# A change to a kernel

A Trainium2 kernel in raw Bass. Each change is traced through the code before it is run; then its result is given, and at the end why.

## The inputs

From the reference program:

~~~python
kernel_name = 'mk_xattn_ffn_d2_seqx_r8_9faff1'
~~~

The reference program's inputs, by name, type and shape:

~~~text
x: float32 [4, 256, 256]
ctx_512: float32 [4, 256, 64]
L0_xattn_Wq: float32 [64, 64]
L0_xattn_Wk: float32 [64, 64]
L0_xattn_gamma_raw: float32 []
L0_ffn_gate_w: float32 [1024, 256]
L0_ffn_up_w: float32 [1024, 256]
L0_ffn_down_w: float32 [256, 1024]
L1_xattn_Wq: float32 [2048, 256]
L1_xattn_w_kc_q: float32 [16, 128, 192]
L1_xattn_w_kc_kv: float32 [16, 128, 64]
L1_xattn_W_qr: float32 [16, 192, 64]
L1_xattn_W_kr: float32 [16, 64, 64]
L1_xattn_Wo: float32 [256, 2048]
L1_ffn_weight: float32 [256, 256]
L1_ffn_scale: float32 [256]
L1_ffn_expert_masks: float32 [32, 256, 256]
L1_ffn_router_w: float32 [32, 256]
~~~

## The kernel

This version passes the check below. Parts that the changes do not touch are left out, as marked.

~~~python
from contextlib import ExitStack
import numpy as np
import concourse.bass as bass
from concourse import mybir
P = 128
F32 = mybir.dt.float32
F16 = mybir.dt.float16
F8 = mybir.dt.float8e4
U32 = mybir.dt.uint32
ALU = mybir.AluOpType
ACT = mybir.ActivationFunctionType
AX_X = mybir.AxisListType.X
B, S, D = 4, 256, 256
T = S // P
C = D // P
DC = 64
TOPK = int(S * 0.3)
ROUNDS = (TOPK + 7) // 8
I = 1024
BLK = 32
H, HK, DQ, R = 16, 128, 192, 64
PAIRS = H // 2
J = 2 * DQ // P
E = 32
EC = 2
NEC = E // EC
EF = 4
EPS = 1e-5
FP8_MAX = 448.0
EXP_BITS = 0x7F800000
ROUND4 = 1.5 * 2.0 ** 20
MIN_NORMAL = 2.0 ** -6
ROUND_INT = 1.5 * 2.0 ** 23
class Count:
    def __init__(self, sem, per_batch, setup=0):
        self.sem, self.per_batch, self.setup = sem, per_batch, setup
    def at(self, b, k):
        return b * self.per_batch + self.setup + k
class Bank:
    def __init__(self, tensor, filled, drained):
        self.tensor, self.filled, self.drained, self.turn = tensor, filled, drained, {}
    def free(self, key):
        return self.turn[key]
    def done(self, key):
        return self.turn[key] + 1
# ... lines 46 to 93 left out
BESIDE = {
# ... lines 95 to 101 left out
FILLS = T * E // EF
# ... lines 103 to 119 left out
def build(nc, x, ctx_nat, ctx_t, adj_wq, adj_wk, gamma, gate_w, up_w, down_w, att_wq, kc_q, kc_kv,
# ... lines 121 to 123 left out
    with ctx:
        def sb(name, cols, dt=F32, parts=P):
            return ctx.enter_context(nc.sbuf_tensor(name, [parts, cols], dt))
        def count(name, per_batch, setup=0):
            return Count(ctx.enter_context(nc.semaphore(name)), per_batch, setup)
        def bank(name, cols):
            return Bank(ctx.enter_context(nc.psum_tensor(name, [P, cols], F32)),
                        ctx.enter_context(nc.semaphore(name + "_filled")),
                        ctx.enter_context(nc.semaphore(name + "_drained")))
        def v3(ap, n):
            return ap.rearrange("p (a b) -> p a b", a=n)
        wA = sb("wA", C * H * DQ)
        wM = sb("wM", 2 * PAIRS * J * P)
        wF = sb("wF", PAIRS * D)
        wG = sb("wG", C * I)
        wU = sb("wU", C * I)
        wD = sb("wD", (I // P) * D)
        wE = sb("wE", C * E * D, F8)
# ... lines 142 to 166 left out
        ffn = sb("ffn", 6144)
# ... lines 168 to 175 left out
        reg = sb("reg", 11264)
        at = [0]
        def part(cols):
            at[0] += cols
            return reg[:, at[0] - cols:at[0]]
        cxn = part(T * DC)
        kvns = [part(T * 3 * DC) for _ in range(2)]
        kvt = part(2 * S)
        xT = part(C * S)
        qcs = part(2 * J * S)
        qkT = part(S)
        attn = [part(4 * S) for _ in range(2)]
        attT = part(4 * S)
        cT = part(PAIRS * S)
        x3 = part(T * D)
        xnat = part(C * S)
        kvtmp = part(T * DC * 2)
# ... lines 193 to 205 left out
        raw_kv = reg[:, 6144:6144 + H * DC]
        raw_kr = reg[:, 7168:7168 + H * 2 * DC]
        raw_wq = wM[:, 0:H * D]
        raw_wo = wE[:, :].bitcast(F32)
        nat = [wU[:, :], wD[:, :], reg[:, 9216:11264]]
        wmag = [ffn[:, 0:2048], masks[:, :], reg[:, 3072:5120]]
        wscale = [wsc[:, 0:64], wsc[:, 64:128]]
        QB = bank("qb", 1024)
        SC = bank("sc", 1024)
        QC = bank("qc", 512)
        TP = bank("tp", 512)
        GA = bank("ga", 512)
        UA = bank("ua", 512)
        by_name = {"QB": QB, "SC": SC, "QC": QC, "TP": TP, "GA": GA, "UA": UA}
        order = tensor_order()
        for step in order:
            for name in banks_of(*step):
                turns = by_name[name].turn
                turns[step] = len(turns)
        def bank_of(*step):
            return by_name[banks_of(*step)[0]]
        ld_x, ld_cxt, ld_cxn = (count(n, 16) for n in ("ld_x", "ld_cxt", "ld_cxn"))
# ... lines 228 to 232 left out
        ld_tab = count("ld_tab", 0, 16 * 7)
        ld_moe = count("ld_moe", 0, 16)
        ld_mask = [count(f"ld_mask{i}", 0) for i in range(2)]
        stored = count("stored", 16)
        half_ready = count("half_ready", 0, 1)
        kr_zero = count("kr_zero", 0, 1)
        m_zero = count("m_zero", 0, 1)
        kv_zero = count("kv_zero", 0, 1)
        gam_t = count("gam_t", 0, 1)
        gam_ready = count("gam_ready", 0, 2)
        w0 = [0, 7, 15, 22]
        w_step = count("w_step", 0, w0[-1])
        w_rounded = count("w_rounded", 0, 2)
        w_ready = count("w_ready", 0, 3)
# ... lines 247 to 259 left out
        q_step = count("q_step", 8 * 3)
        hq_ready = count("hq_ready", 3)
        thg_ready = count("thg_ready", 4)
        xn3_ready = count("xn3_ready", T)
        kv_step = count("kv_step", 4)
        kv_ready = count("kv_ready", 1)
        qc_ready = count("qc_ready", PAIRS)
        nmax_ready = count("nmax_ready", PAIRS)
        exp_done = count("exp_done", 3 * PAIRS)
        rsum_ready = count("rsum_ready", PAIRS)
        attn_ready = count("attn_ready", PAIRS)
        xn4_ready = count("xn4_ready", T)
        xhi_ready = count("xhi_ready", 1)
# ... lines 273 to 282 left out
        def ln_small(i):
            o = 24 * i
            st = small[:, o:o + 12].rearrange("p (t s) -> p t s", t=T)
            mv = small[:, o + 12:o + 16].rearrange("p (t s) -> p t s", t=T)
            return st, mv, small[:, o + 16:o + 18], small[:, o + 18:o + 20], small[:, o + 20:o + 22], small[:, o + 22:o + 24]
        @block.sync
        def _(sp):
            def load_a(b):
                sp.wait_ge(y2_ready.sem, y2_ready.at(b, 0))
                sp.dma_start(v3(xb[:, :], T), x[b].rearrange("(t p) d -> p t d", p=P)).then_inc(ld_x.sem, 16)
                if b >= 1:
                    sp.wait_ge(GA.filled, GA.done(("adjacency", b - 1)))
                sp.dma_start(cxt[:, :], ctx_t[b]).then_inc(ld_cxt.sem, 16)
            def load_b(b):
                if b == 0:
                    sp.wait_ge(SC.filled, SC.done(("fold_q", H // 2 - 1)))
                else:
                    sp.wait_ge(kv_ready.sem, kv_ready.at(b, 0))
                sp.dma_start(v3(cxn, T), ctx_nat[b].rearrange("(t p) d -> p t d", p=P)).then_inc(ld_cxn.sem, 16)
# ... lines 302 to 335 left out
        def _(pe):
            def mm(dst, lhsT, rhs, start=True, stop=True, check=True):
                return nc.tensor.matmul(dst, lhsT, rhs, start=start, stop=stop, skip_group_check=not check)
            def turn(dst, src):
                return nc.tensor.transpose(dst, src, idn[:, :])
            def fold_q(n):
                k = bank_of("fold_q", n)
                if n == 0:
                    pe.wait_ge(ld_fold_q.sem, 32)
                pe.wait_ge(k.drained, k.free(("fold_q", n)))
                for c in range(C):
                    for hh in range(2):
                        h = 2 * n + hh
                        last = mm(k.tensor[:, c * 512 + hh * DQ:c * 512 + (hh + 1) * DQ],
                                  raw_wq[:, h * D + c * P:h * D + (c + 1) * P], raw_q[:, h * DQ:(h + 1) * DQ])
                last.then_inc(k.filled, 1)
            def fold_k(n):
                j, half = divmod(n, 2)
                k = bank_of("fold_k", n)
                if n == 0:
                    pe.wait_ge(ld_fold_k.sem, 48)
                pe.wait_ge(k.drained, k.free(("fold_k", n)))
                for a in range(4):
                    o = k.tensor[:, a * P:(a + 1) * P]
                    parts = {0: ((0, 0, 0, P),), 1: ((0, 0, P, 64), (1, 64, 0, 64)), 2: ((1, 0, DC, P),)}[j]
                    for hh, lo, q0, w in parts:
                        h = 2 * (4 * half + a) + hh
                        last = mm(o[lo:lo + w, :], raw_qr[:, h * DQ + q0:h * DQ + q0 + w], raw_kr[:, h * P:(h + 1) * P])
                last.then_inc(k.filled, 1)
            def fold_o(n):
                k = bank_of("fold_o", n)
                if n == 0:
                    pe.wait_ge(ld_fold_o.sem, 32)
                pe.wait_ge(k.drained, k.free(("fold_o", n)))
                for pp in range(2):
                    for hh in range(2):
                        h = 4 * n + 2 * pp + hh
                        last = mm(k.tensor[hh * 64:(hh + 1) * 64, pp * D:(pp + 1) * D],
                                  raw_kv[:, h * DC:(h + 1) * DC], raw_wo[:, h * D:(h + 1) * D])
                last.then_inc(k.filled, 1)
# ... lines 376 to 388 left out
            def adjacency(b):
                key = ("adjacency", b)
                if b == 0:
                    pe.wait_ge(ld_adj.sem, 64)
                pe.wait_ge(ld_cxt.sem, ld_cxt.at(b, 16))
                pe.wait_ge(GA.drained, GA.free(key))
                mm(GA.tensor[0:DC, 0:S], awq[:, :], cxt[:, :])
                mm(GA.tensor[0:DC, S:2 * S], awk[:, :], cxt[:, :]).then_inc(GA.filled, 1)
                pe.wait_ge(GA.drained, GA.done(key))
                pe.wait_ge(UA.drained, UA.free(key))
                for t in range(T):
                    last = mm(UA.tensor[:, t * S:(t + 1) * S], qk0[:, t * P:(t + 1) * P], qk0[:, S:2 * S])
                last.then_inc(UA.filled, 1)
            def adjacency_turn(b):
                pe.wait_ge(am_ready.sem, am_ready.at(b, T))
                pe.wait_ge(GA.drained, GA.free(("adjacency_turn", b)))
                for r in range(T):
                    for c in range(T):
                        last = turn(GA.tensor[:, r * S + c * P:r * S + (c + 1) * P], am[:, c * S + r * P:c * S + (r + 1) * P])
                last.then_inc(GA.filled, 1)
            def ffn_in(b):
                pe.wait_ge(hq_ready.sem, hq_ready.at(b, 1))
                pe.wait_ge(UA.drained, UA.free(("ffn_in", b)))
                for c in range(C):
                    for t in range(T):
                        last = turn(UA.tensor[:, c * S + t * P:c * S + (t + 1) * P], hq[:, t * D + c * P:t * D + (c + 1) * P])
                last.then_inc(UA.filled, 1)
# ... lines 416 to 428 left out
            def hidden_turn(b, t):
                key = ("hidden_turn", b, t)
                pe.wait_ge(hq_ready.sem, hq_ready.at(b, 2 + t))
                for k, j0 in ((GA, 0), (UA, 4)):
                    pe.wait_ge(k.drained, k.free(key))
                    for j in range(4):
                        last = turn(k.tensor[:, j * P:(j + 1) * P], hq[:, (j0 + j) * P:(j0 + j + 1) * P])
                    last.then_inc(k.filled, 1)
            def ffn_down(b, t):
                pe.wait_ge(GA.drained, GA.free(("ffn_down", b, t)))
                if b == 0 and t == 0:
                    pe.wait_ge(UA.drained, UA.done(("turn_w", 2, 3)))
                pe.wait_ge(UA.drained, UA.done(("hidden_turn", b, t)))
                for j in range(I // P):
                    last = mm(GA.tensor[:, 0:D], hqT[:, j * P:(j + 1) * P], wD[:, j * D:(j + 1) * D], j == 0, j == I // P - 1)
                last.then_inc(GA.filled, 1)
            def keys_turn(b):
                kvn = kvns[b % 2]
                pe.wait_ge(kv_ready.sem, kv_ready.at(b, 1))
                pe.wait_ge(TP.drained, TP.free(("keys_turn", b)))
                for g in range(2):
                    for t in range(T):
                        o = t * 3 * DC + g * DC
                        last = turn(TP.tensor[:, g * S + t * P:g * S + (t + 1) * P], kvn[:, o:o + P])
                last.then_inc(TP.filled, 1)
            def turn_x(key, ready):
                b = key[1]
                pe.wait_ge(ready.sem, ready.at(b, T))
                pe.wait_ge(TP.drained, TP.free(key))
                for c in range(C):
                    for t in range(T):
                        last = turn(TP.tensor[:, c * S + t * P:c * S + (t + 1) * P], xnat[:, t * D + c * P:t * D + (c + 1) * P])
                last.then_inc(TP.filled, 1)
            def x_turn(b):
                turn_x(("x_turn", b), xn3_ready)
            def moe_turn(b):
                turn_x(("moe_turn", b), xn4_ready)
            def project_tile(p, j):
                for c in range(C):
                    w = c * H * DQ + (J * p + j) * P
                    last = mm(QB.tensor[:, j * S:(j + 1) * S], wA[:, w:w + P], xT[:, c * S:(c + 1) * S], c == 0, c == C - 1)
                return last
            def project_first(b, p):
                if p == 0:
                    pe.wait_ge(TP.drained, TP.done(("x_turn", b)))
                pe.wait_ge(QB.drained, QB.free(("project", b, p)))
                project_tile(p, 0)
            def project(b, p):
                for j in range(1, J):
                    last = project_tile(p, j)
                last.then_inc(QB.filled, 1)
            def to_keys(b, p):
                pe.wait_ge(QB.drained, QB.done(("project", b, p)))
                pe.wait_ge(QC.drained, QC.free(("to_keys", b, p)))
                o = QC.tensor
                def w(g, j):
                    m0 = ((g * PAIRS + p) * J + j) * P
                    return wM[:, m0:m0 + P]
                def q(g, j):
                    return qcs[:, (g * J + j) * S:(g * J + j + 1) * S]
                mm(o[:, 0:S], w(0, 1), q(0, 1), True, False, check=False)
                mm(o[:, 0:S], w(1, 1), q(1, 1), False, False, check=False)
                for g in range(2):
                    mm(o[0:DC, 0:S], w(g, 0)[:, 0:DC], q(g, 0), False, False, check=False)
                    last = mm(o[DC:P, 0:S], w(g, 2)[:, DC:P], q(g, 2), False, g == 1, check=False)
                last.then_inc(QC.filled, 1)
            def scores(b, p):
                pe.wait_ge(QC.drained, QC.done(("to_keys", b, p)))
                pe.wait_ge(SC.drained, SC.free(("scores", b, p)))
                for hh in range(2):
                    for t in range(T):
                        o = (2 * hh + t) * S
                        last = mm(SC.tensor[:, o:o + S], qkT[:, t * P:(t + 1) * P], kvt[:, hh * S:(hh + 1) * S])
                last.then_inc(SC.filled, 1)
            def attn_turn(b, p, hh):
                pe.wait_ge(attn_ready.sem, attn_ready.at(b, p + 1))
                pe.wait_ge(TP.drained, TP.free(("attn_turn", b, p, hh)))
                for c in range(T):
                    for t in range(T):
                        last = turn(TP.tensor[:, c * S + t * P:c * S + (t + 1) * P],
                                    attn[p % 2][:, (2 * hh + t) * S + c * P:(2 * hh + t) * S + (c + 1) * P])
                last.then_inc(TP.filled, 1)
            def context(b, p):
                kvn = kvns[b % 2]
                pe.wait_ge(TP.drained, TP.done(("attn_turn", b, p, 1)))
                pe.wait_ge(QB.drained, QB.free(("context", b, p)))
                for hh in range(2):
                    for c in range(T):
                        last = mm(QB.tensor[DC * hh:DC * (hh + 1), 0:S], kvn[:, c * 3 * DC:c * 3 * DC + DC],
                                  attT[:, (2 * hh + c) * S:(2 * hh + c + 1) * S], c == 0, c == T - 1)
                last.then_inc(QB.filled, 1)
            def att_out(b):
                pe.wait_ge(QB.drained, QB.done(("context", b, PAIRS - 1)))
                pe.wait_ge(QC.drained, QC.free(("att_out", b)))
                for t in range(T):
                    for p in range(PAIRS):
                        last = mm(QC.tensor[:, t * D:(t + 1) * D], cT[:, p * S + t * P:p * S + (t + 1) * P],
                                  wF[:, p * D:(p + 1) * D], p == 0, p == PAIRS - 1)
                last.then_inc(QC.filled, 1)
            def logits(b):
                pe.wait_ge(TP.drained, TP.done(("moe_turn", b)))
                pe.wait_ge(QC.drained, QC.free(("logits", b)))
                for t in range(T):
                    for c in range(C):
                        last = mm(QC.tensor[:, t * E:(t + 1) * E], x4T[:, c * S + t * P:c * S + (t + 1) * P],
                                  rtr[:, c * E:(c + 1) * E], c == 0, c == C - 1)
                last.then_inc(QC.filled, 1)
            def expert(b, f):
                q, t = divmod(f, T)
# ... lines 538 to 556 left out
        def _(act):
            def drain(bank, key, dst, src):
                act.wait_ge(bank.filled, bank.done(key))
                nc.scalar.copy(dst, src).then_inc(bank.drained, 1)
            def fold_q(n):
                k = bank_of("fold_q", n)
                drain(k, ("fold_q", n), v3(wA[:, :], C)[:, :, n * 384:(n + 1) * 384], v3(k.tensor[:, :], 2)[:, :, 0:384])
            def fold_k(n):
                j, half = divmod(n, 2)
                k = bank_of("fold_k", n)
                act.wait_ge(k.filled, k.done(("fold_k", n)))
                src = k.tensor[:, :].rearrange("p (a g d) -> p g a d", a=4, g=2)
                dst = wM[:, :].rearrange("p (g a j m) -> p g a j m", g=2, a=PAIRS, j=J)[:, :, 4 * half:4 * half + 4, j, :]
                for lo, hi, col in {0: ((0, P, 0),), 1: ((0, 64, 0), (64, P, DC)), 2: ((0, P, DC),)}[j]:
                    for g in range(2):
                        last = nc.scalar.copy(dst[lo:hi, g, :, col:col + DC], src[lo:hi, g])
                last.then_inc(k.drained, 1)
            def fold_o(n):
                k = bank_of("fold_o", n)
                drain(k, ("fold_o", n), wF[:, n * 512:(n + 1) * 512], k.tensor[:, 0:512])
            def turn_w(m, n):
                k = bank_of("turn_w", m, n)
                drain(k, ("turn_w", m, n), (wG, wU, wD)[m][:, n * 512:(n + 1) * 512], k.tensor[:, :])
            def norm(b, i, dst, src, ready):
                _, _, r, nb, a1, b1 = ln_small(i)
                scale, bias = (a1, b1) if i == 0 else (r, nb)
                act.wait_ge(ln_ready[i].sem, ln_ready[i].at(b, ln_ready[i].per_batch))
                for t in range(T):
                    nc.scalar.activation(dst[:, t * D:(t + 1) * D], src[:, t * D:(t + 1) * D], ACT.Identity,
                                         bias=bias[:, t:t + 1], scale=scale[:, t:t + 1]).then_inc(ready.sem, 1)
            def adjacency(b):
                drain(GA, ("adjacency", b), qk0[:, :], GA.tensor[0:DC, :])
            def adjacency_tanh(b):
                act.wait_ge(UA.drained, UA.done(("adjacency", b)))
                nc.scalar.activation(th[:, :], sim[:, :], ACT.Tanh, scale=1.0 / 32).then_inc(th_ready.sem, 1)
            def ffn_in(b):
                drain(UA, ("ffn_in", b), xqT, UA.tensor[:, :])
            def ffn_up(b, u):
                act.wait_ge(GA.filled, GA.done(("ffn_up", b, u)))
                act.wait_ge(UA.drained, UA.free(("ffn_up", b, u)))
                nc.scalar.activation(sg[:, :], GA.tensor[:, :], ACT.Tanh, scale=0.5).then_inc(thg_ready.sem, 1)
            def hidden_turn(b, t):
                drain(GA, ("hidden_turn", b, t), hqT[:, 0:512], GA.tensor[:, :])
                drain(UA, ("hidden_turn", b, t), hqT[:, 512:1024], UA.tensor[:, :])
            def keys_turn(b):
                drain(TP, ("keys_turn", b), kvt, TP.tensor[:, :])
            def x_turn(b):
                drain(TP, ("x_turn", b), xT, TP.tensor[:, :])
            def to_keys(b, p):
                drain(QC, ("to_keys", b, p), qkT, QC.tensor[:, 0:S])
            def attn_turn(b, p, hh):
                drain(TP, ("attn_turn", b, p, hh), attT[:, hh * 512:(hh + 1) * 512], TP.tensor[:, :])
            def softmax(b, p):
                act.wait_ge(nmax_ready.sem, nmax_ready.at(b, p + 1))
                for k in range(4):
                    o = 4 * (p % 2) + k
                    nc.scalar.activation(attn[p % 2][:, k * S:(k + 1) * S], SC.tensor[:, k * S:(k + 1) * S], ACT.Exp,
                                         bias=nmax[:, o:o + 1], accum_out=ssum[:, o:o + 1])\
                        .then_inc(exp_done.sem if k < 3 else SC.drained, 1)
            def context(b, p):
                if b >= 1:
                    act.wait_ge(QC.filled, QC.done(("att_out", b - 1)))
                drain(QB, ("context", b, p), cT[:, p * S:(p + 1) * S], QB.tensor[:, 0:S])
            def moe_turn(b):
                if b == 0:
                    act.wait_ge(mask_used.sem, NEC)
                drain(TP, ("moe_turn", b), x4T, TP.tensor[:, :])
                act.wait_ge(TP.drained, TP.done(("moe_turn", b)))
                nc.scalar.copy(xhi[:, :], x4T).then_inc(xhi_ready.sem, 1)
            def route_exp(b):
                act.wait_ge(rt_step.sem, rt_step.at(b, 2))
                nc.scalar.activation(ex, df, ACT.Exp).then_inc(ex_done.sem, 1)
            def expert(b, m):
                key = ("expert", b, T * m)
                k = bank_of(*key)
                if m == 0:
                    act.wait_ge(rt_step.sem, rt_step.at(b, 7))
                    if b >= 1:
                        act.wait_ge(stored.sem, stored.at(b, 0))
                act.wait_ge(k.filled, k.done(key))
                for half in range(2):
                    n = 2 * m + half
                    if n > 0 and summed.at(b, max(n - 2, 0)) > 0:
                        act.wait_ge(summed.sem, summed.at(b, max(n - 2, 0)))
                    for i in range(2):
                        e = EF * m + 2 * half + i
                        dst = acc[:, 0, i] if n == 0 else scaled[half][:, i * D:(i + 1) * D]
                        nc.scalar.activation(dst, k.tensor[:, (2 * half + i) * D:(2 * half + i + 1) * D], ACT.Copy,
                                             scale=selw[:, 0, e:e + 1])\
                            .then_inc(k.drained if 2 * half + i == EF - 1 else scaled_step.sem, 1)
            def moe_norm(b):
                act.wait_ge(QC.drained, QC.done(("att_out", b)))
                norm(b, 3, xnat, x3, xn4_ready)
            act.wait_ge(ld_adj.sem, 64)
            nc.scalar.activation(gam[:, 1:2], gam[:, 0:1], ACT.Tanh, scale=0.5).then_inc(gam_t.sem, 1)
            adjacency(0)
            adjacency_tanh(0)
            for n in range(H // 2):
                fold_q(n)
            norm(0, 0, y2, xb, y2_ready)
            act.wait_ge(m_zero.sem, 1)
            for n in range(2 * J):
                fold_k(n)
            for n in range(4):
                fold_o(n)
            for n in range(4):
                turn_w(0, n)
# ... lines 664 to 719 left out
        def _(dve):
            def quantise(step, q0, free, f0, src, dst, mag, scale, blocks, part=None):
                def blk(ap):
                    return v3(ap, blocks)
# ... lines 724 to 744 left out
            def round_off(b, n, dst, mag):
                dve.wait_ge(q_step.sem, q_step.at(b, 8 * n + 7))
                nc.vector.tensor_tensor(dst, dst, mag, ALU.subtract).then_inc(q_step.sem, 1)
            def quantise_w(m):
                if m == 2:
                    dve.wait_ge(QC.filled, QC.done(("fold_k", 2 * J - 1)))
                quantise(w_step, w0[m], w_ready, m - 1, nat[m], nat[m], wmag[m], wscale[m % 2], 64)
                if m == 1:
                    dve.wait_ge(w_step.sem, w0[m] + 7)
                    nc.vector.tensor_tensor(nat[m], nat[m], wmag[m], ALU.subtract).then_inc(w_step.sem, 1)
            def quantise_in(b):
                quantise(q_step, q_step.at(b, 0), hq_ready, hq_ready.at(b, 0), xn, qy[:, 0:512], qm[:, 0:512], qsc[:, 0:16], 16)
                round_off(b, 0, qy[:, 0:512], qm[:, 0:512])
            def quantise_hidden(b, t, part=None):
                n = 1 + t
                quantise(q_step, q_step.at(b, 8 * n), hq_ready, hq_ready.at(b, n), hid, qy, qm, qsc[:, 0:32], 32, part)
                if part != 0:
                    round_off(b, n, qy, qm)
            def stats(b, i, src):
                st, mv = ln_small(i)[:2]
                for t in range(T):
                    nc.vector.bn_stats(st[:, t, :], src[:, t * D:(t + 1) * D]).then_inc(ln_stats[i].sem, 1)
                for t in range(T):
                    dve.wait_ge(ln_stats[i].sem, ln_stats[i].at(b, t + 1))
                    nc.vector.bn_aggr(mv[:, t, :], st[:, t, :]).then_inc(ln_mv[i].sem, 1)
            def adjacency(b):
                dve.wait_ge(UA.filled, UA.done(("adjacency", b)))
                nc.vector.tensor_copy(sim[:, :], UA.tensor[:, :]).then_inc(UA.drained, 1)
                dve.wait_ge(ld_x.sem, ld_x.at(b, 16))
                stats(b, 0, xb)
# ... lines 775 to 790 left out
            def masked(b):
                dve.wait_ge(th1_ready.sem, th1_ready.at(b, 1))
                for t in range(T):
                    thr = top[:, t * 8 + (TOPK - 1) % 8:t * 8 + (TOPK - 1) % 8 + 1]
                    dve.wait_ge(topk_step.sem, topk_step.at(b, len(topk) - T + 1 + t))
                    nc.vector.scalar_tensor_tensor(am[:, t * S:(t + 1) * S], sim[:, t * S:(t + 1) * S], thr,
                                                   th[:, t * S:(t + 1) * S], ALU.is_ge, ALU.mult).then_inc(am_ready.sem, 1)
            def adjacency_out(b):
                key = ("adjacency_turn", b)
                dve.wait_ge(am_ready.sem, am_ready.at(b, T))
                dve.wait_ge(GA.filled, GA.done(key))
                nc.vector.tensor_tensor(am[:, :], am[:, :], GA.tensor[:, :], ALU.add).then_inc(GA.drained, 1)
                dve.wait_ge(GA.drained, GA.done(key))
                dve.wait_ge(y2_ready.sem, y2_ready.at(b, T))
                dve.wait_ge(gam_ready.sem, 2)
                nc.vector.scalar_tensor_tensor(x1[:, :], am[:, :], gam[:, 3:4], y2[:, :], ALU.mult, ALU.add).then_inc(x1_ready.sem, 1)
                dve.wait_ge(x1_ready.sem, x1_ready.at(b, 1))
                stats(b, 1, x1)
            def ffn_in(b):
                dve.wait_ge(xn_ready.sem, xn_ready.at(b, T))
                if b == 0:
                    dve.wait_ge(w_ready.sem, 1)
                quantise_in(b)
            def ffn_up(b, u):
                key = ("ffn_up", b, u)
                t, half = divmod(u, 2)
                dve.wait_ge(thg_ready.sem, thg_ready.at(b, u + 1))
                nc.vector.scalar_tensor_tensor(sg[:, :], sg[:, :], 1.0, GA.tensor[:, :], ALU.add, ALU.mult).then_inc(GA.drained, 1)
                dve.wait_ge(GA.drained, GA.done(key))
                dve.wait_ge(UA.filled, UA.done(key))
                nc.vector.scalar_tensor_tensor(hid[:, half * 512:(half + 1) * 512], sg[:, :], 0.5, UA.tensor[:, :],
                                               ALU.mult, ALU.mult).then_inc(UA.drained, 1)
                if half == 1:
                    dve.wait_ge(UA.drained, UA.done(key))
                    quantise_hidden(b, t, 0)
            def ffn_down(b, t):
                dve.wait_ge(GA.filled, GA.done(("ffn_down", b, t)))
                if b >= 2:
                    dve.wait_ge(QC.drained, QC.done(("att_out", b - 2)))
                nc.vector.tensor_tensor(x2[b % 2][:, t * D:(t + 1) * D], x1[:, t * D:(t + 1) * D], GA.tensor[:, 0:D],
                                        ALU.add).then_inc(GA.drained, 1)
                if t == T - 1:
                    dve.wait_ge(GA.drained, GA.done(("ffn_down", b, t)))
                    stats(b, 2, x2[b % 2])
            def rotate(b, p):
                key = ("project", b, p)
                if p == 0:
                    dve.wait_ge(ld_tab.sem, 112)
                dve.wait_ge(QB.filled, QB.done(key))
                if p >= 1:
                    dve.wait_ge(QC.filled, QC.done(("to_keys", b, p - 1)))
                for g, tab in enumerate((cosq, sinq)):
                    nc.vector.tensor_tensor(qcs[:, g * J * S:(g + 1) * J * S], QB.tensor[:, 0:J * S], tab[:, :],
                                            ALU.mult).then_inc(qc_ready.sem if g == 0 else QB.drained, 1)
            def row_max(b, p):
                dve.wait_ge(SC.filled, SC.done(("scores", b, p)))
                nc.vector.tensor_reduce(nmax[:, 4 * (p % 2):4 * (p % 2) + 4], v3(SC.tensor[:, :], 4), AX_X, ALU.max,
                                        negate=True).then_inc(nmax_ready.sem, 1)
            def row_sum(b, p):
                o = 4 * (p % 2)
                dve.wait_ge(SC.drained, SC.done(("scores", b, p)))
                nc.vector.reciprocal(rsum[:, o:o + 4], ssum[:, o:o + 4]).then_inc(rsum_ready.sem, 1)
            def att_out(b):
                dve.wait_ge(QC.filled, QC.done(("att_out", b)))
                dve.wait_ge(o_ready.sem, o_ready.at(b, 0))
                nc.vector.tensor_tensor(x3, x2[b % 2][:, :], QC.tensor[:, :], ALU.add).then_inc(QC.drained, 1)
                dve.wait_ge(QC.drained, QC.done(("att_out", b)))
                stats(b, 3, x3)
            def routing(b):
                mx, es, wt, rm = (small[:, 96 + 2 * i:98 + 2 * i] for i in range(4))
                key = ("logits", b)
                def wide(s):
                    return s.unsqueeze(2).to_broadcast([P, T, E])
# ... lines 864 to 927 left out
            dve.wait_ge(ld_moe.sem, 16)
            nc.vector.tensor_scalar(tern[:, :], tern[:, :], 2.0, ROUND_INT, ALU.mult, ALU.add).then_inc(tern_step.sem, 1)
            dve.wait_ge(tern_step.sem, 1)
            nc.vector.tensor_scalar(tern[:, :], tern[:, :], ROUND_INT, 1.0, ALU.subtract, ALU.min).then_inc(tern_step.sem, 1)
            dve.wait_ge(tern_step.sem, 2)
            nc.vector.tensor_scalar(tern[:, :], tern[:, :], -1.0, None, ALU.max).then_inc(tern_step.sem, 1)
            for b in range(B):
                more = b + 1 < B
                rotate(b, 0)
                if more:
                    adjacency(b + 1)
                rotate(b, 1)
                if b >= 1:
                    att_out(b - 1)
                beside = {"adjacency_turn": adjacency_out, "ffn_up": ffn_up, "ffn_down": ffn_down}
                for p in range(PAIRS):
                    first, second = BESIDE.get(p, ([], [])) if more else ([], [])
                    row_max(b, p)
                    row_sum(b, p)
                    if more:
                        if p < 2:
                            top_rounds(b + 1, 2 * p)
                        if p == 3:
                            ffn_in(b + 1)
                        if p in (5, 6):
                            quantise_hidden(b + 1, p - 5, 1)
                    if p + 2 < PAIRS:
                        rotate(b, p + 2)
                    if p == 0 and b >= 1:
                        routing(b - 1)
                    for name, *args in first:
                        if name in beside:
                            beside[name](b + 1, *args)
# ... lines 961 to 976 left out
        def _(pool):
            def ts(dst, src, s1, s2, o1, o2=None):
                if o2 is None:
                    return nc.gpsimd.tensor_scalar(dst, src, s1, None, o1)
                return nc.gpsimd.tensor_scalar(dst, src, s1, s2, o1, o2)
            def dequant(ready, src, dst, scale, blocks):
                nc.gpsimd.tensor_tensor(v3(dst, blocks), v3(src, blocks),
                                        scale.unsqueeze(2).to_broadcast([P, blocks, BLK]), ALU.mult).then_inc(ready.sem, 1)
            def dequant_w(m):
                pool.wait_ge(w_step.sem, w0[m + 1])
                if m != 1:
                    nc.gpsimd.tensor_tensor(nat[m], nat[m], wmag[m], ALU.subtract).then_inc(w_rounded.sem, 1)
                    pool.wait_ge(w_rounded.sem, 1 + m // 2)
                dequant(w_ready, nat[m], nat[m], wscale[m % 2], 64)
            def rstd(b, i):
                _, mv, r, nb, a1, b1 = ln_small(i)
                step, ready = ln_step[i], ln_ready[i]
                pool.wait_ge(ln_mv[i].sem, ln_mv[i].at(b, T))
                ts(r, mv[:, :, 1], EPS, None, ALU.add).then_inc(step.sem, 1)
                ts(nb, mv[:, :, 0], -1.0, None, ALU.mult).then_inc(step.sem, 1)
                pool.wait_ge(step.sem, step.at(b, 2))
                nc.gpsimd.tensor_tensor(r, r, halfneg[:, :], ALU.pow).then_inc(step.sem, 1)
                pool.wait_ge(step.sem, step.at(b, 3))
                last = nc.gpsimd.tensor_tensor(nb, nb, r, ALU.mult)
                if i == 0:
                    last.then_inc(step.sem, 1)
                    pool.wait_ge(step.sem, step.at(b, 4))
                    ts(a1, r, gam[:, 2:3], 1.0, ALU.mult, ALU.add).then_inc(ready.sem, 1)
                    ts(b1, nb, gam[:, 2:3], None, ALU.mult).then_inc(ready.sem, 1)
                else:
                    last.then_inc(ready.sem, 1)
            def adjacency(b):
                pool.wait_ge(th_ready.sem, th_ready.at(b, 1))
                ts(th[:, :], th[:, :], 1.0, None, ALU.add).then_inc(th1_ready.sem, 1)
                rstd(b, 0)
            def ffn_in(b):
                if b >= 1:
                    pool.wait_ge(UA.filled, UA.done(("hidden_turn", b - 1, 1)))
                pool.wait_ge(q_step.sem, q_step.at(b, 8))
                dequant(hq_ready, qy[:, 0:512], hq[:, 0:512], qsc[:, 0:16], 16)
            def ffn_up(b, t):
                pool.wait_ge(UA.filled, UA.done(("ffn_in", b) if t == 0 else ("hidden_turn", b, 0)))
                pool.wait_ge(q_step.sem, q_step.at(b, 8 * (2 + t)))
                dequant(hq_ready, qy, hq, qsc[:, 0:32], 32)
            def keys(b):
# ... lines 1022 to 1027 left out
                c3, cs, sn = v3(cxn, T), v3(cosk[:, :], T), v3(sink[:, :], T)
                nc.gpsimd.tensor_tensor(a, c3, cs, ALU.mult).then_inc(kv_step.sem, 1)
                nc.gpsimd.tensor_tensor(r[:, :, 0:hw], c3[:, :, hw:DC], sn[:, :, 0:hw], ALU.mult).then_inc(kv_step.sem, 1)
                nc.gpsimd.tensor_tensor(r[:, :, hw:DC], c3[:, :, 0:hw], sn[:, :, hw:DC], ALU.mult).then_inc(kv_step.sem, 1)
                pool.wait_ge(kv_step.sem, kv_step.at(b, 3))
                if b >= 2:
                    pool.wait_ge(QB.filled, QB.done(("context", b - 2, PAIRS - 1)))
                k4 = kvns[b % 2].rearrange("p (t u d) -> p t u d", t=T, u=3)
                nc.gpsimd.tensor_tensor(k4[:, :, 0, :], a, r, ALU.add).then_inc(kv_step.sem, 1)
                nc.gpsimd.tensor_tensor(k4[:, :, 2, :], a, r, ALU.add).then_inc(kv_ready.sem, 1)
            def attention(b, p):
                o = 4 * (p % 2)
                pool.wait_ge(rsum_ready.sem, rsum_ready.at(b, p + 1))
                a = v3(attn[p % 2], 4)
                nc.gpsimd.tensor_tensor(a, a, rsum[:, o:o + 4].unsqueeze(2).to_broadcast([P, 4, S]),
                                        ALU.mult).then_inc(attn_ready.sem, 1)
            def result(b):
                o, o3 = acc[:, :, 0], v3(x3, T)
                last = ("expert", b, FILLS - 1)
                pool.wait_ge(bank_of(*last).drained, bank_of(*last).done(last))
                pool.wait_ge(summed.sem, summed.at(b, FILLS - 1))
                nc.gpsimd.tensor_tensor(o, o, acc[:, :, 1], ALU.add).then_inc(osum.sem, 1)
                pool.wait_ge(osum.sem, osum.at(b, 1))
                nc.gpsimd.tensor_tensor(o, o, scl[:, :].unsqueeze(1).to_broadcast([P, T, D]), ALU.mult).then_inc(o_step.sem, 1)
                pool.wait_ge(o_step.sem, o_step.at(b, 1))
                nc.gpsimd.tensor_tensor(o, o, o3, ALU.add).then_inc(o_ready.sem, 1)
                pool.wait_ge(o_ready.sem, o_ready.at(b, 1))
                pool.dma_start(out[b].rearrange("(t p) d -> p t d", p=P), o).then_inc(stored.sem, 16)
# ... lines 1056 to 1069 left out
            def expert_weights(n):
                we = wE[:, :].rearrange("p (c e o) -> p c e o", c=C, e=E)
                src = masks[:, (n % 2) * 1024:(n % 2 + 1) * 1024].rearrange("p (c e o) -> p c e o", c=C, e=EC)
                if n == 0:
                    pool.wait_ge(tern_step.sem, 3)
                    pool.wait_ge(SC.filled, SC.done(("fold_o", 3)))
                pool.wait_ge(ld_mask[n % 2].sem, 16 * (n // 2 + 1))
                for c in range(C):
                    last = nc.gpsimd.tensor_tensor(we[:, c, n * EC:(n + 1) * EC, :], src[:, c],
                                                   tern[:, c * D:(c + 1) * D].unsqueeze(1).to_broadcast([P, EC, D]),
                                                   ALU.mult, saturate=False)
                last.then_inc(mask_used.sem, 1)
            acc_rows = masks[:, 0:T * 2 * D]
            nc.gpsimd.memset(halfneg[:, :], -0.5).then_inc(half_ready.sem, 1)
            nc.gpsimd.memset(raw_kr, 0.0).then_inc(kr_zero.sem, 1)
            pool.wait_ge(half_ready.sem, 1)
            pool.wait_ge(gam_ready.sem, 2)
            adjacency(0)
            pool.wait_ge(SC.filled, SC.done(("fold_q", H // 2 - 1)))
            nc.gpsimd.memset(wM[:, :], 0.0).then_inc(m_zero.sem, 1)
            for m in range(2):
                dequant_w(m)
                if m == 0:
                    rstd(0, 1)
            for i in range(2):
                last = nc.gpsimd.memset(kvns[i].rearrange("p (t u d) -> p t u d", t=T, u=3)[:, :, 1, :], 0.0)
            last.then_inc(kv_zero.sem, 1)
            pool.wait_ge(kv_zero.sem, 1)
            ffn_in(0)
            dequant_w(2)
            for t in range(T):
                ffn_up(0, t)
                if t == 0:
                    keys(0)
# ... lines 1104 to 1137 left out
    def rope(length, dim):
        inv = (1.0 / 10000.0 ** (np.arange(0, dim, 2, dtype=np.float32) / np.float32(dim))).astype(np.float32)
        f = np.arange(length, dtype=np.float32)[:, None] * inv[None, :]
        return np.repeat(np.sin(f), 2, axis=-1).astype(np.float32), np.repeat(np.cos(f), 2, axis=-1).astype(np.float32)
# ... lines 1142 to 1153 left out
    def a(name):
        return np.asarray(i[name])
# ... lines 1156 to 1175 left out
_INS = ["x", "ctx_nat", "ctx_t", "adj_wq", "adj_wk", "gamma", "gate_w", "up_w", "down_w", "att_wq", "kc_q", "kc_kv",
        "qr_t", "kr_t", "wo_t", "moe_w", "moe_scale", "moe_masks", "router", "cos_q", "sin_q", "cos_k", "sin_k",
        "ident", "rank"]
def kernel(**inputs):
# ... lines 1180 to 1184 left out
    for name in _INS:
        arrays[f"in_{name}"] = laid[name]
        args.append(nc.dram_tensor(f"in_{name}", laid[name].shape, mybir.dt.from_np(laid[name].dtype),
                                   kind="ExternalInput").ap())
    out = nc.dram_tensor("out_0", (B, S, D), F32, kind="ExternalOutput").ap()
# ... lines 1190 to 1193 left out
~~~

## The check

Each version is built for the chip and then run in the instruction-level simulator with its race detector on. The run must end, and the outputs must be finite and agree with the reference within bounds. A version can fail by a data race, a semaphore race, a deadlock, NaN or inf, wrong values, a read of memory that it has not written, or a refusal by the build. The simulator fills memory that was never written with NaN and refuses most reads of bytes that still belong to an earlier tile. The race detector takes semaphore waits and drains, with what follows from them, as order. Queue order serves between TensorE's matmuls and transposes, except in the row-tile case below; on another engine it does not order a compute instruction's write after an earlier compute instruction's read, whatever the distance. It also counts as data races, when nothing orders them, two engines on one PSUM bank and 32-partition quadrant, reads included; two matmuls from different row tiles of one tiling mode into one bank and quadrant; and two Pool instructions in which different Q7 cores both read or both write the same 16 partitions, the cores being counted from each operand's start partition. A wait on an engine's compute instruction covers its earlier compute instructions. Most reads of SBUF or PSUM bytes last written under another tensor's name are refused, padding included.

## Change 1, to the kernel above

~~~diff
--- before.py
+++ after.py
@@ -132,7 +132,7 @@
                         ctx.enter_context(nc.semaphore(name + "_drained")))
         def v3(ap, n):
             return ap.rearrange("p (a b) -> p a b", a=n)
-        wA = sb("wA", C * H * DQ)
+        wA_hi, wA_lo = (sb(n, C * H * DQ, F16) for n in ("wA_hi", "wA_lo"))
         wM = sb("wM", 2 * PAIRS * J * P)
         wF = sb("wF", PAIRS * D)
         wG = sb("wG", C * I)
@@ -179,11 +179,11 @@
             at[0] += cols
             return reg[:, at[0] - cols:at[0]]
         cxn = part(T * DC)
-        kvns = [part(T * 3 * DC) for _ in range(2)]
-        kvt = part(2 * S)
-        xT = part(C * S)
+        kvns = [part(T * 2 * DC) for _ in range(2)]
+        key_hi, key_lo = (part(S // 2).bitcast(F16) for _ in range(2))
+        xT_hi, xT_lo = (part(C * S // 2).bitcast(F16) for _ in range(2))
+        qk = part(S).bitcast(F16)
         qcs = part(2 * J * S)
-        qkT = part(S)
         attn = [part(4 * S) for _ in range(2)]
         attT = part(4 * S)
         cT = part(PAIRS * S)
@@ -209,6 +209,7 @@
         raw_wo = wE[:, :].bitcast(F32)
         nat = [wU[:, :], wD[:, :], reg[:, 9216:11264]]
         wmag = [ffn[:, 0:2048], masks[:, :], reg[:, 3072:5120]]
+        wA_full = [ffn[:, 2048:2816], ffn[:, 2816:3584]]
         wscale = [wsc[:, 0:64], wsc[:, 64:128]]
         QB = bank("qb", 1024)
         SC = bank("sc", 1024)
@@ -236,8 +237,9 @@
         stored = count("stored", 16)
         half_ready = count("half_ready", 0, 1)
         kr_zero = count("kr_zero", 0, 1)
-        m_zero = count("m_zero", 0, 1)
-        kv_zero = count("kv_zero", 0, 1)
+        m_zero = count("m_zero", 0, 2)
+        wA_copy = count("wA_copy", 0, H // 2)
+        wA_ready = count("wA_ready", 0, H // 2)
         gam_t = count("gam_t", 0, 1)
         gam_ready = count("gam_ready", 0, 2)
         w0 = [0, 7, 15, 22]
@@ -263,6 +265,10 @@
         xn3_ready = count("xn3_ready", T)
         kv_step = count("kv_step", 4)
         kv_ready = count("kv_ready", 1)
+        key_hi_ready = count("key_hi_ready", 1)
+        xT_hi_ready = count("xT_hi_ready", 1)
+        qk_hi_ready = count("qk_hi_ready", 2 * PAIRS)
+        qk_lo_ready = count("qk_lo_ready", PAIRS)
         qc_ready = count("qc_ready", PAIRS)
         nmax_ready = count("nmax_ready", PAIRS)
         exp_done = count("exp_done", 3 * PAIRS)
@@ -446,10 +452,8 @@
                 kvn = kvns[b % 2]
                 pe.wait_ge(kv_ready.sem, kv_ready.at(b, 1))
                 pe.wait_ge(TP.drained, TP.free(("keys_turn", b)))
-                for g in range(2):
-                    for t in range(T):
-                        o = t * 3 * DC + g * DC
-                        last = turn(TP.tensor[:, g * S + t * P:g * S + (t + 1) * P], kvn[:, o:o + P])
+                for t in range(T):
+                    last = turn(TP.tensor[:, t * P:(t + 1) * P], kvn[:, t * P:(t + 1) * P])
                 last.then_inc(TP.filled, 1)
             def turn_x(key, ready):
                 b = key[1]
@@ -464,13 +468,17 @@
             def moe_turn(b):
                 turn_x(("moe_turn", b), xn4_ready)
             def project_tile(p, j):
-                for c in range(C):
-                    w = c * H * DQ + (J * p + j) * P
-                    last = mm(QB.tensor[:, j * S:(j + 1) * S], wA[:, w:w + P], xT[:, c * S:(c + 1) * S], c == 0, c == C - 1)
+                parts = [(wx, xx, c) for wx, xx in ((wA_hi, xT_hi), (wA_lo, xT_hi), (wA_hi, xT_lo)) for c in range(C)]
+                for i, (wx, xx, c) in enumerate(parts):
+                    o = c * H * DQ + (J * p + j) * P
+                    last = mm(QB.tensor[:, j * S:(j + 1) * S], wx[:, o:o + P], xx[:, c * S:(c + 1) * S],
+                              i == 0, i == len(parts) - 1)
                 return last
             def project_first(b, p):
                 if p == 0:
                     pe.wait_ge(TP.drained, TP.done(("x_turn", b)))
+                    if b == 0:
+                        pe.wait_ge(wA_ready.sem, H // 2)
                 pe.wait_ge(QB.drained, QB.free(("project", b, p)))
                 project_tile(p, 0)
             def project(b, p):
@@ -498,7 +506,9 @@
                 for hh in range(2):
                     for t in range(T):
                         o = (2 * hh + t) * S
-                        last = mm(SC.tensor[:, o:o + S], qkT[:, t * P:(t + 1) * P], kvt[:, hh * S:(hh + 1) * S])
+                        q = qk[:, hh * S + t * P:hh * S + (t + 1) * P]
+                        mm(SC.tensor[:, o:o + S], q, key_hi[:, :], True, False)
+                        last = mm(SC.tensor[:, o:o + S], q, key_lo[:, :], False, True)
                 last.then_inc(SC.filled, 1)
             def attn_turn(b, p, hh):
                 pe.wait_ge(attn_ready.sem, attn_ready.at(b, p + 1))
@@ -514,7 +524,7 @@
                 pe.wait_ge(QB.drained, QB.free(("context", b, p)))
                 for hh in range(2):
                     for c in range(T):
-                        last = mm(QB.tensor[DC * hh:DC * (hh + 1), 0:S], kvn[:, c * 3 * DC:c * 3 * DC + DC],
+                        last = mm(QB.tensor[DC * hh:DC * (hh + 1), 0:S], kvn[:, c * 2 * DC:c * 2 * DC + DC],
                                   attT[:, (2 * hh + c) * S:(2 * hh + c + 1) * S], c == 0, c == T - 1)
                 last.then_inc(QB.filled, 1)
             def att_out(b):
@@ -560,7 +570,12 @@
                 nc.scalar.copy(dst, src).then_inc(bank.drained, 1)
             def fold_q(n):
                 k = bank_of("fold_q", n)
-                drain(k, ("fold_q", n), v3(wA[:, :], C)[:, :, n * 384:(n + 1) * 384], v3(k.tensor[:, :], 2)[:, :, 0:384])
+                act.wait_ge(k.filled, k.done(("fold_q", n)))
+                src = v3(k.tensor[:, :], C)[:, :, 0:384]
+                if n >= 2:
+                    act.wait_ge(wA_ready.sem, n - 1)
+                nc.scalar.copy(v3(wA_full[n % 2], C), src).then_inc(wA_copy.sem, 1)
+                nc.scalar.copy(v3(wA_hi[:, :], C)[:, :, n * 384:(n + 1) * 384], src).then_inc(k.drained, 1)
             def fold_k(n):
                 j, half = divmod(n, 2)
                 k = bank_of("fold_k", n)
@@ -599,11 +614,16 @@
                 drain(GA, ("hidden_turn", b, t), hqT[:, 0:512], GA.tensor[:, :])
                 drain(UA, ("hidden_turn", b, t), hqT[:, 512:1024], UA.tensor[:, :])
             def keys_turn(b):
-                drain(TP, ("keys_turn", b), kvt, TP.tensor[:, :])
+                act.wait_ge(TP.filled, TP.done(("keys_turn", b)))
+                nc.scalar.copy(key_hi, TP.tensor[:, 0:S]).then_inc(key_hi_ready.sem, 1)
             def x_turn(b):
-                drain(TP, ("x_turn", b), xT, TP.tensor[:, :])
+                act.wait_ge(TP.filled, TP.done(("x_turn", b)))
+                nc.scalar.copy(xT_hi, TP.tensor[:, :]).then_inc(xT_hi_ready.sem, 1)
             def to_keys(b, p):
-                drain(QC, ("to_keys", b, p), qkT, QC.tensor[:, 0:S])
+                act.wait_ge(QC.filled, QC.done(("to_keys", b, p)))
+                for hh in range(2):
+                    r = slice(hh * DC, (hh + 1) * DC)
+                    nc.scalar.copy(qk[r, hh * S:(hh + 1) * S], QC.tensor[r, 0:S]).then_inc(qk_hi_ready.sem, 1)
             def attn_turn(b, p, hh):
                 drain(TP, ("attn_turn", b, p, hh), attT[:, hh * 512:(hh + 1) * 512], TP.tensor[:, :])
             def softmax(b, p):
@@ -654,7 +674,7 @@
             for n in range(H // 2):
                 fold_q(n)
             norm(0, 0, y2, xb, y2_ready)
-            act.wait_ge(m_zero.sem, 1)
+            act.wait_ge(m_zero.sem, 2)
             for n in range(2 * J):
                 fold_k(n)
             for n in range(4):
@@ -832,6 +852,20 @@
                 if t == T - 1:
                     dve.wait_ge(GA.drained, GA.done(("ffn_down", b, t)))
                     stats(b, 2, x2[b % 2])
+            def low(dst, src, hi):
+                return nc.vector.tensor_tensor(dst, src, hi, ALU.subtract)
+            def keys_turn(b):
+                dve.wait_ge(key_hi_ready.sem, key_hi_ready.at(b, 1))
+                low(key_lo, TP.tensor[:, 0:S], key_hi).then_inc(TP.drained, 1)
+            def x_turn(b):
+                dve.wait_ge(xT_hi_ready.sem, xT_hi_ready.at(b, 1))
+                low(xT_lo, TP.tensor[:, :], xT_hi).then_inc(TP.drained, 1)
+            def to_keys(b, p):
+                dve.wait_ge(qk_hi_ready.sem, qk_hi_ready.at(b, 2 * (p + 1)))
+                for hh in range(2):
+                    r, other = slice(hh * DC, (hh + 1) * DC), slice((1 - hh) * DC, (2 - hh) * DC)
+                    low(qk[other, hh * S:(hh + 1) * S], QC.tensor[r, 0:S], qk[r, hh * S:(hh + 1) * S])\
+                        .then_inc(qk_lo_ready.sem if hh == 0 else QC.drained, 1)
             def rotate(b, p):
                 key = ("project", b, p)
                 if p == 0:
@@ -933,9 +967,12 @@
             nc.vector.tensor_scalar(tern[:, :], tern[:, :], -1.0, None, ALU.max).then_inc(tern_step.sem, 1)
             for b in range(B):
                 more = b + 1 < B
+                keys_turn(b)
+                x_turn(b)
                 rotate(b, 0)
                 if more:
                     adjacency(b + 1)
+                to_keys(b, 0)
                 rotate(b, 1)
                 if b >= 1:
                     att_out(b - 1)
@@ -951,6 +988,8 @@
                             ffn_in(b + 1)
                         if p in (5, 6):
                             quantise_hidden(b + 1, p - 5, 1)
+                    if p + 1 < PAIRS:
+                        to_keys(b, p + 1)
                     if p + 2 < PAIRS:
                         rotate(b, p + 2)
                     if p == 0 and b >= 1:
@@ -1032,9 +1071,9 @@
                 pool.wait_ge(kv_step.sem, kv_step.at(b, 3))
                 if b >= 2:
                     pool.wait_ge(QB.filled, QB.done(("context", b - 2, PAIRS - 1)))
-                k4 = kvns[b % 2].rearrange("p (t u d) -> p t u d", t=T, u=3)
+                k4 = kvns[b % 2].rearrange("p (t u d) -> p t u d", t=T, u=2)
                 nc.gpsimd.tensor_tensor(k4[:, :, 0, :], a, r, ALU.add).then_inc(kv_step.sem, 1)
-                nc.gpsimd.tensor_tensor(k4[:, :, 2, :], a, r, ALU.add).then_inc(kv_ready.sem, 1)
+                nc.gpsimd.tensor_tensor(k4[:, :, 1, :], a, r, ALU.add).then_inc(kv_ready.sem, 1)
             def attention(b, p):
                 o = 4 * (p % 2)
                 pool.wait_ge(rsum_ready.sem, rsum_ready.at(b, p + 1))
@@ -1085,16 +1124,25 @@
             pool.wait_ge(half_ready.sem, 1)
             pool.wait_ge(gam_ready.sem, 2)
             adjacency(0)
+            for n in range(H // 2):
+                k = bank_of("fold_q", n)
+                pool.wait_ge(wA_copy.sem, n + 1)
+                pool.wait_ge(k.drained, k.done(("fold_q", n)))
+                o = slice(n * 384, (n + 1) * 384)
+                nc.gpsimd.tensor_tensor(v3(wA_lo[:, :], C)[:, :, o], v3(wA_full[n % 2], C), v3(wA_hi[:, :], C)[:, :, o],
+                                        ALU.subtract).then_inc(wA_ready.sem, 1)
             pool.wait_ge(SC.filled, SC.done(("fold_q", H // 2 - 1)))
-            nc.gpsimd.memset(wM[:, :], 0.0).then_inc(m_zero.sem, 1)
+            shared = wM[:, :].rearrange("p (g j m) -> p g j m", j=J, m=P)[:, :, 1, :]
+            pool.wait_ge(wA_ready.sem, H // 2)
+            for lo in range(2):
+                if lo == 1:
+                    pool.wait_ge(m_zero.sem, 1)
+                nc.gpsimd.memset(shared[lo * DC:(lo + 1) * DC, :, (1 - lo) * DC:(2 - lo) * DC], 0.0).then_inc(m_zero.sem, 1)
+            pool.wait_ge(m_zero.sem, 2)
             for m in range(2):
                 dequant_w(m)
                 if m == 0:
                     rstd(0, 1)
-            for i in range(2):
-                last = nc.gpsimd.memset(kvns[i].rearrange("p (t u d) -> p t u d", t=T, u=3)[:, :, 1, :], 0.0)
-            last.then_inc(kv_zero.sem, 1)
-            pool.wait_ge(kv_zero.sem, 1)
             ffn_in(0)
             dequant_w(2)
             for t in range(T):
~~~

### Trace

1. Diff, hunk by hunk.
 - `wA` (F32, 6144 columns) becomes `wA_hi`, `wA_lo` (F16, 6144 each), with the same bytes.
 - `reg` parts: `kvns` go from 384 to 256 columns each. `kvt`, `xT` and `qkT` give way to F16 views `key_hi/lo`, `xT_hi/lo` and `qk`.
 - `wA_full` is two 768-column slots in `ffn` 2048:3584.
 - Semaphores: `m_zero` now 2; `kv_zero` removed; `wA_copy`, `wA_ready`, `key_hi_ready`, `xT_hi_ready`, `qk_hi_ready`, `qk_lo_ready` new.
 - PE: `keys_turn` (2 transposes), `project_tile` (6 matmuls), `scores` (two matmuls per output), `context` stride 128.
 - ACT: `fold_q`, `keys_turn`, `x_turn`, `to_keys` write F16 high parts.
 - DVE: `low` writes the low parts and now drains TP and QC.
 - Pool: `wA_lo` loop, partial memset of `wM`, no `kvns` memset.

2. `reg` addresses. New: cxn 0:128, kvns 128:640, key 640:896, xT 896:1408, qk 1408:1664, qcs 1664:3200, attn 3200:5248, attT 5248:6272, cT 6272:8320, x3 8320:8832, xnat 8832:9344, kvtmp 9344:9600. The old end was 10112, so the printed parts shrink by 512. Lines 193 to 205 are left out.
 - Does the shift meet an early user? `xnat` now overlaps `raw_kr` 7168:9216 as well as `nat[2]` 9216:11264. It is written by ACT `norm`, after ACT itself waited `k.filled` for every `fold_k`, whose PE reads are the last of `raw_kr`. Its `nat[2]` part is read by `turn_w(2, n)`, drained on ACT too.
 - `kvtmp` was inside `nat[2]` before and still is; the guard in `keys` is left out.
 - `attn` and `qcs` overlap `wmag[2]` 3072:5120. Their first writes follow `project(0,0)`, hence x_turn and the FFN, hence `w_ready` 3.

3. `ffn` 2048:3584 under `wA_full`. `wmag[0]` is 0:2048, so it is disjoint. Could another `ffn` user write there during `fold_q`? The exact slices are left out. `quantise_in(0)` waits `w_ready` 1, and `norm(0,1)` waits `ln_ready[1]`. Both are signalled by Pool after its eight subtracts, and a wait covers Pool's earlier instructions. No printed write precedes that.

4. `fold_q` and the Pool loop, run by hand.
 - n=0: ACT copies into slot 0, `wA_copy`=1, then the high copy increments `k.drained`. Pool waits `wA_copy` 1 and drained done, then subtracts; `wA_ready`=1.
 - n=2: ACT waits `wA_ready` ≥ 1, so slot 0 has been read. n=7: waits 6, and the subtract of n=5 makes it 6. Pool ends at 8.
 - Is there a cycle? Pool reaches the loop after `adjacency(0)`, which needs `th_ready` (ACT, before fold_q) and `ln_mv` from DVE `stats`, which needs `UA.filled` and `ld_x`. The printed part of that chain needs no fold_q.
 - Shapes: PSUM `[128,2,512]` cut to 384, slot `[128,2,384]`, `wA_hi` `[128,2,384]`. Pool operands are all SBUF.

5. `wM` zeros. The `fold_k` blocks: j=0 fills columns 0:64, j=2 fills 64:128, and j=1 fills rows 0:64 at column 0 and rows 64:128 at column 64. `to_keys` reads `w(g, 0)[:, 0:DC]`, `w(g, 2)[:, DC:P]` and full `w(g,1)`. Only the j=1 off-diagonal quarters need zero. `shared` (index j=1 of 16 groups) covers rows 0:64 columns 64:128 and rows 64:128 columns 0:64. That matches.
 - Pool core conflict: cores are counted from the start partition, so the lo=1 memset gives partitions 64:128 to other cores than the subtract did. `wA_ready` 8 and `m_zero` 1 are waited on first, and `m_zero` 2 afterwards. ACT waits `m_zero` 2 before fold_k.
 - The raw_wq reads are over by the `SC.filled` wait for fold_q 7.

6. Removed `kv_zero`. Its wait goes with the memset of the middle third. `k4` with u=2 writes both halves of every 128-column group, so `keys_turn` transposes only written bytes: rows 0:64 and 64:128 both hold k. `context` reads `c * 2 * DC`, 64 wide. `kv_ready`, on the later Pool instruction, covers the first write.

7. Score algebra. `qk` columns 0:256 hold head 0 high in rows 0:64 and low in rows 64:128; columns 256:512 hold head 1 high in rows 64:128 and low in rows 0:64. Against a doubled key, K=128 yields (high+low)·key_hi, then key_lo is added. The projection drops only low·low. F16 loss is about 2^-22 relative, apart from subnormals.
 - Each `start` group in a bank closes before the next opens, so clearing bits harms nothing: the Trainium skill's PSUM page says `first_mm` clears bits, not data.

8. Operand rules for `low`. One PSUM and one SBUF input with F16 SBUF output; the same page allows one PSUM tensor input on VectorE. In `to_keys` the output starts at partition 64 or 0, opposite to the inputs. The Vector hang rule concerns two SBUF inputs in different quadrants, and here there is only one SBUF input.

9. Races on `qk`. DVE waits `qk_hi_ready.at(b, 2 * (p + 1))`: 2 at p=0, 10 at p=4, 16 at p=7, from two ACT copies per p. PE scores wait `QC.drained`, on DVE's second `low`, which covers the first. The ACT copy for p+1 follows `QC.filled` of to_keys(p+1), which follows `QC.drained` of p, so DVE's reads are over. PE's scores(p) reads depend on PE order, which is left out; the old `qkT` drain met the same question with the same single buffer and the same `QC.filled` wait.
 - ACT and DVE reads of QC and TP are separated by the high semaphores, so no bank conflict arises there.

10. `key_lo`, `xT_lo`. DVE waits on ACT, ACT waited `TP.filled`, and project waits `TP.drained` of x_turn, incremented by DVE after `key_lo`. For b ≥ 1 DVE has already passed row_max(b-1,7), so PE's scores reads of the old key_lo are done; rotate(b-1,7) closes the `xT_lo` reads.

11. Could DVE draining deadlock? Order per batch: keys_turn, x_turn, rotate 0, adjacency(b+1), to_keys 0, rotate 1, att_out(b-1), then per p row_max, row_sum, to_keys(p+1), rotate(p+2).
 - rotate(b,1) already waited `QC.filled` of to_keys(b,0) ahead of att_out(b-1), so att_out follows to_keys(b,0) in QC.
 - If QC put to_keys(b,1) before att_out(b-1), or to_keys(b,2) before logits(b-1), DVE would block itself. `tensor_order` is left out, and nothing printed shows that order.
 - Middle trip p=3: to_keys(4) needs rotate(4), done at p=2, and QC drained by to_keys(3), also done at p=2. Last trip: p=7 skips both. These advance.

12. Weighing. No printed line yields a certain fault. The riskiest new access is DVE's `low` on `qk` across partitions, closed by the `qk_hi_ready` wait and by `QC.drained` on the second instruction. The remaining doubt is a deadlock through the unseen bank order. The forecast is a pass.

Verdict before the run: it passes the check (chance of passing: 75 in 100).

### Result

The version passed the check.

## Why change 1 passed

A near version failed with a data race:

~~~text
RaceCondition: Serialization hazard (Pool instruction with Q7 core 4 writing SBUF partitions 64-79 then Pool instruction with Q7 core 0 writing SBUF partitions 64-79): the earlier instruction is Pool instruction #22 and engine Pool is only synchronized with Pool instructions through #20 when the current instruction issues; two Q7 cores both reading, or both writing, the same 16 SBUF partitions at the same time can corrupt data and hang the Pool engine (seen on trn2 hardware). Make the Pool engine wait for the earlier instruction's completion before it issues the current one.
Earlier instruction:
[cut]
~~~

From that version to this one:

~~~diff
--- before.py
+++ after.py
@@ -1134,6 +1134,10 @@
             pool.wait_ge(SC.filled, SC.done(("fold_q", H // 2 - 1)))
             shared = wM[:, :].rearrange("p (g j m) -> p g j m", j=J, m=P)[:, :, 1, :]
+            pool.wait_ge(wA_ready.sem, H // 2)
             for lo in range(2):
+                if lo == 1:
+                    pool.wait_ge(m_zero.sem, 1)
                 nc.gpsimd.memset(shared[lo * DC:(lo + 1) * DC, :, (1 - lo) * DC:(2 - lo) * DC], 0.0).then_inc(m_zero.sem, 1)
+            pool.wait_ge(m_zero.sem, 2)
             for m in range(2):
                 dequant_w(m)
~~~

The place most easily broken is the pair of half-height memsets of `shared`. The `wA_lo` subtract spans 128 partitions from start 0, so Q7 core 4 writes partitions 64-79. The `lo == 1` memset starts at partition 64, so there core 0 writes 64-79. The rule, from the message and the stated check, is that two cores may not both write the same 16 partitions unless a wait that covers the earlier instruction's completion, or an explicit drain, stands in between. The Trainium skill's GPSIMD page agrees that consecutive Pool instructions are no barrier between Q7 cores.

The near version lacked the three waits. Its message has core 4 writing 64-79 in #22, then core 0, with Pool synchronized only through #20. The `lo == 0` memset uses cores 0-3 on rows 0:64, so #22 is likely the last subtract (n=7). `pool.wait_ge(wA_ready.sem, H // 2)` asks for all 8 subtracts and closes that pair.

`pool.wait_ge(m_zero.sem, 2)` protects the other side, where `dequant_w(0)` again covers 64-79 from start 0; removing that wait alone is not run. The two memsets touch disjoint rows, so by this rule the `m_zero` 1 wait between them is not what the message called for. The original kernel cleared `wM[:, :]` from start 0, which kept the core map unchanged.

On a chip. No chip run of this version is shown, and a pass in the simulator leaves that open.

The trace in hindsight. The forecast was right. Step 5 decided it: it counted cores from the start partition and closed both sides with `wA_ready` 8 and `m_zero` 2. Step 12 named DVE's `low` on `qk` as the riskiest access, while the near version broke on the Pool memset. Steps 2, 3, 9 and 11 rest partly on left-out lines: the guard in `keys`, other `ffn` users, PE order and `tensor_order`. The pass settles the deadlock doubt of step 11, and for the simulator the `qk` and `ffn` reuse doubts. Step 10 treated the low parts; it did not trace the overwrite of `key_hi` and `xT_hi` for b ≥ 1, which the run also accepts.

To carry over. When a full-height Pool operation is replaced by ones that start at another partition, recount the Q7 cores from each start, and look for a completion wait both before and after wherever different cores meet the same 16 partitions.
